# A change to a kernel

A Trainium2 kernel in Tile. Each change is traced through the code before it is run; then its result is given, and at the end why.

## The inputs

The reference program's inputs, by name, type and shape:

~~~text
x: float32 [4, 1024, 256]
ctx_1024: float32 [4, 77, 256]
_lenS2: int32 [4]
L0_attn_ln_w: float32 [256]
L0_attn_ln_b: float32 [256]
L0_attn_Wq: float32 [256, 256]
L0_attn_Wk: float32 [256, 256]
L0_attn_Wv: float32 [256, 512]
L0_attn_conv_q: float32 [256, 4]
L0_attn_conv_k: float32 [256, 4]
L0_attn_conv_v: float32 [512, 4]
L0_attn_Wb: float32 [256, 4]
L0_attn_Wa: float32 [256, 4]
L0_attn_A_log: float32 [4]
L0_attn_dt_bias: float32 [4]
L0_attn_Wg: float32 [256, 512]
L0_attn_norm_w: float32 [128]
L0_attn_Wo: float32 [512, 256]
L0_xattn_Wq: float32 [256, 1024]
L0_xattn_Wk: float32 [256, 1024]
L0_xattn_Wv: float32 [256, 1024]
L0_xattn_Wo: float32 [1024, 256]
L0_xattn_q_norm_w: float32 [64]
L0_xattn_k_norm_w: float32 [64]
L0_ffn_router_w: float32 [8, 256]
L0_ffn_gate_w: float32 [8, 256, 512]
L0_ffn_gate_b: float32 [8, 512]
L0_ffn_up_w: float32 [8, 256, 512]
L0_ffn_up_b: float32 [8, 512]
L0_ffn_down_w: float32 [8, 512, 256]
L0_ffn_down_b: float32 [8, 256]
~~~

## The kernel

This version passes the check below. Parts that the changes do not touch are left out, as marked.

~~~python
from contextlib import ExitStack
import numpy as np
import concourse.bass as bass
import concourse.tile as tile
from concourse import mybir
from concourse._compat import with_exitstack
F32 = mybir.dt.float32
I32 = mybir.dt.int32
AF = mybir.ActivationFunctionType
ALU = mybir.AluOpType
AX = mybir.AxisListType
PSUM = bass.MemoryType.PSUM
P = 128
B, T, D = 4, 1024, 256
NS = T // P
KC = D // P
H, HK, HV = 4, 64, 128
DV = H * HV
NCH = (2 * D + DV) // P
NQK = 2 * D // P
KCONV = 4
HALO = KCONV - 1
XH, XD, SC = 16, 64, 77
XC = XH * XD // P
# ... lines 25 to 31 stand in the diff
EW = 2 * KC * FF + FC * D
B_G, B_U, B_D = 0, NE * FF, 2 * NE * FF
C_LNW, C_LNB = 0, KC
C_CONV = 2 * KC
C_XQ = C_CONV + NCH * KCONV
C_XK = C_XQ + 1
C_GB = C_XK + 1
C_UB = C_GB + NE * FC
# ... lines 40 to 68 stand in the diff
    narrow[:, N_HEAD : N_HEAD + 2] = k // XD == np.arange(2)
# ... lines 70 to 76 stand in the diff
    nc = tc.nc
    mm = nc.tensor.matmul
    def bc(ap, shape):
        return ap.to_broadcast(shape)
    const = ctx.enter_context(tc.tile_pool(name="const", bufs=1))
    keep = ctx.enter_context(tc.tile_pool(name="keep", bufs=1))
    ps_pool = ctx.enter_context(tc.tile_pool(name="ps", bufs=8, space=PSUM))
    def bank(name):
        return ps_pool.tile([P, 512], F32, tag="bank", name=name)
    sq = const.tile([P, NSQ, P], F32, name="sq")
    nc.sync.dma_start(out=sq, in_=a["consts"])
    nw = const.tile([P, NNARROW], F32, name="nw")
    nc.sync.dma_start(out=nw, in_=a["narrow"])
    cols = const.tile([P, NCOLS], F32, name="cols")
    nc.sync.dma_start(out=cols, in_=a["cols"])
    rows = const.tile([P, NROWS], F32, name="rows")
    nc.sync.dma_start(out=rows, in_=a["rows"])
    ident, le, gt, nge, ones = (sq[:, n, :] for n in (K_ID, K_LE, K_GT, K_NGE, K_ONE))
    rw = const.tile([P, KC, NE], F32, name="rw")
# ... lines 96 to 101 stand in the diff
        nc.sync.dma_start(out=xt, in_=a["x"][:, i * P : (i + 1) * P, :].rearrange("b p d -> p b d"))
        xs.append(xt)
    xg = tc.dram_tile([NROW, D], F32, name="xg")
    yg = tc.dram_tile([NT * P, D], F32, name="yg")
    bd = tc.dram_tile([2 * NE * FC, P], F32, name="bd")
    pbr = bank("pbr")
    nc.tensor.transpose(pbr[0 : 2 * NE * FC, 0:P], cols[:, C_GB:NCOLS], ident)
    br = const.tile([2 * NE * FC, P], F32, name="br")
    nc.vector.tensor_copy(br, pbr[0 : 2 * NE * FC, 0:P])
# ... lines 111 to 119 stand in the diff
    def rsqrt(pool, src, n, eps, scale, name):
        r = pool.tile([P, n], F32, tag=name, name=name, bufs=4)
        nc.vector.tensor_scalar(r, src, scale, eps, ALU.mult, ALU.add)
        nc.gpsimd.tensor_tensor(r, r, nhalf[:, :n], ALU.pow)
        return r
    def layernorm(pool, dst, src, name):
        st = pool.tile([P, 6], F32, tag=f"st{name}", name=f"st{name}", bufs=4)
        mv = pool.tile([P, 2], F32, tag=f"mv{name}", name=f"mv{name}", bufs=4)
        nc.vector.bn_stats(st, src)
        nc.vector.bn_aggr(mv, st)
        r = rsqrt(pool, mv[:, 1:2], 1, EPS, 1.0, f"rs{name}")
        nc.vector.tensor_scalar(dst, src, mv[:, 0:1], r, ALU.subtract, ALU.mult)
    def interleave(*gens):
        gens = list(gens)
        while gens:
            for g in list(gens):
                if next(g, gens) is gens:
                    gens.remove(g)
# ... lines 138 to 144 stand in the diff
    off = 0
    for name, n in (("L0_attn_Wq", D), ("L0_attn_Wk", D), ("L0_attn_Wv", DV)):
        nc.scalar.dma_start(
            out=wqkv[:, :, off : off + n], in_=a[name].rearrange("(c p) n -> p c n", p=P)
        )
        off += n
    nc.scalar.dma_start(out=wba, in_=a["wba"].rearrange("(c p) n -> p c n", p=P))
    wg = wp.tile([P, KC, DV], F32, name="wg")
# ... lines 153 to 170 stand in the diff
            layernorm(slab, n, xs[i][:, b, :], "a")
            nrm.append(n)
        for c in range(KC):
            pt = bank("pt")
            for b in range(B):
                nc.tensor.transpose(
                    pt[:, b * P : (b + 1) * P], nrm[b][:, c * P : (c + 1) * P], ident
# ... lines 178 to 185 stand in the diff
                ALU.add,
            )
        pb = bank("pb")
        pba = pb[:, 0 : B * 2 * H].rearrange("p (b n) -> p b n", b=B)
        for b in range(B):
# ... lines 191 to 197 stand in the diff
                )
        yield
        def small(name):
            return slab.tile([P, B, H], F32, tag=name, name=name)
        beta, za, u, s, s2, p, g = (small(n) for n in ("beta", "za", "u", "s", "s2", "p", "g"))
        nc.scalar.activation(beta, pba[:, :, 0:H], AF.Exp, scale=-1.0)
        nc.vector.tensor_tensor(
            za,
            pba[:, :, H : 2 * H],
            bc(rows[:, R_DT : R_DT + H].unsqueeze(1), [P, B, H]),
            ALU.add,
        )
        nc.vector.tensor_scalar_add(beta, beta, 1.0)
        nc.vector.reciprocal(beta, beta)
        nc.vector.scalar_tensor_tensor(u, za, -1.0, za, ALU.mult, ALU.max)
        nc.scalar.activation(u, u, AF.Exp, scale=-1.0)
        nc.vector.tensor_scalar_add(s, u, 2.0)
        nc.vector.reciprocal(s, s)
# ... lines 216 to 223 left out
        nc.vector.tensor_tensor(g, g, bc(nega.unsqueeze(1), [P, B, H]), ALU.mult)
        nc.vector.tensor_scalar_max(g, g, -1e30)
        pd = bank("pd")
        for n, m in enumerate((le, gt, ones)):
            mm(
                pd[:, n * B * H : (n + 1) * B * H],
                lhsT=m,
                rhs=g.rearrange("p b h -> p (b h)"),
                start=True,
                stop=True,
            )
# ... lines 235 to 463 stand in the diff
            mm(
                po[:, h * HV : (h + 1) * HV],
                lhsT=bp[:, h, 1, :],
                rhs=y[:, h, :],
                start=False,
                stop=h == H - 1,
            )
        pst = bank("pst")
        for h in range(H):
# ... lines 473 to 493 stand in the diff
        osq = work("sqr", [P, H, HV], bufs=3)
# ... lines 495 to 568 stand in the diff
    kbd = xk.tile([P, XC, B, 2 * SC], F32, name="kbd")
    nc.gpsimd.memset(kbd, 0.0)
    vs = xk.tile([SC, B, XH * XD], F32, name="vs")
    ctx_scope = ExitStack()
    cp = ctx_scope.enter_context(tc.tile_pool(name="cp", bufs=2))
    cx = cp.tile([SC, B, D], F32, name="cx", bufs=1)
    nc.sync.dma_start(out=cx, in_=a["ctx_1024"].rearrange("b s d -> s b d"))
    leni = cp.tile([P, B], I32, name="leni", bufs=1)
# ... lines 577 to 580 left out
    nc.vector.tensor_scalar(alive, lens[:SC], nw[:SC, N_PART : N_PART + 1], None, ALU.is_gt)
    bias = xk.tile([P, B, SC], F32, name="bias")
    for b in range(B):
        nc.vector.tensor_scalar(
            bias[:, b, :], nw[:, N_POS : N_POS + SC], lens[:, b : b + 1], -1e9, ALU.is_ge, ALU.mult
        )
    wqk = xk.tile([P, 1], F32, name="wqk")
    nc.vector.tensor_tensor(wqk, cols[:, C_XQ : C_XQ + 1], cols[:, C_XK : C_XK + 1], ALU.mult)
    cT = cp.tile([P, KC, B * SC], F32, name="cT", bufs=1)
    for c in range(KC):
        pt = bank("pc")
        for b in range(B):
            nc.tensor.transpose(
                pt[:, b * SC : (b + 1) * SC], cx[:, b, c * P : (c + 1) * P], ident[:SC, :SC]
            )
        nc.vector.tensor_copy(cT[:, c, :], pt[:, 0 : B * SC])
    def context(b):
        def projected(w, j):
            ps = bank("pkv")
            for kc in range(KC):
                mm(
                    ps[:SC, :],
                    lhsT=cT[:, kc, b * SC : (b + 1) * SC],
                    rhs=w[:, kc, j * 512 : (j + 1) * 512],
                    start=kc == 0,
                    stop=kc == KC - 1,
                )
            return ps[:SC, :]
        for j in range(2):
            pv = projected(xwv, j)
            yield
            nc.scalar.copy(vs[:, b, j * 512 : (j + 1) * 512], pv)
        for j in range(2):
            pk = projected(xwk, j)
            yield
            pk3 = pk.rearrange("p (h d) -> p h d", d=XD)
            ksq = cp.tile([SC, XH // 2, XD], F32, tag="ksq", name="ksq")
            nc.scalar.activation(ksq, pk3, AF.Square)
            ks = cp.tile([SC, XH // 2], F32, tag="ks", name="ks")
            nc.vector.tensor_reduce(ks, ksq, AX.X, ALU.add)
            kr = cp.tile([SC, XH // 2], F32, tag="kr", name="kr")
            nc.vector.tensor_scalar(kr, ks, 1.0 / XD, EPS, ALU.mult, ALU.add)
            nc.gpsimd.tensor_tensor(kr, kr, nhalf[:SC, : XH // 2], ALU.pow)
            nc.gpsimd.tensor_scalar_mul(kr, kr, alive[:, b : b + 1])
            kn = cp.tile([SC, XH // 2, XD], F32, tag="kn", name="kn", bufs=4)
            nc.vector.tensor_tensor(kn, pk3, bc(kr.unsqueeze(2), [SC, XH // 2, XD]), ALU.mult)
            yield
            pt = bank("pkt")
            for c in range(4):
                nc.tensor.transpose(
                    pt[:, c * SC : (c + 1) * SC],
                    kn[:, 2 * c : 2 * c + 2, :].rearrange("p h d -> p (h d)"),
                    ident[:SC, :SC],
                )
            yield
            for q in range(2):
                r = slice(q * XD, (q + 1) * XD)
                nc.vector.tensor_scalar_mul(
                    kbd[r, 4 * j : 4 * j + 4, b, q * SC : (q + 1) * SC],
                    pt[r, 0 : 4 * SC].rearrange("p (c s) -> p c s", s=SC),
                    wqk[r],
                )
    interleave(*(context(b) for b in range(B)))
    ctx_scope.close()
    xkv_scope.close()
    xq = x_scope.enter_context(tc.tile_pool(name="xq", bufs=2))
    def queries(i, t):
        xT = xp.tile([P, KC, B * P], F32, tag="xT", name="xT", bufs=1)
        for c in range(KC):
            pt = bank("pxt")
            for b in range(B):
                nc.tensor.transpose(
                    pt[:, b * P : (b + 1) * P], xs[i][:, b, c * P : (c + 1) * P], ident
                )
            yield
            nc.scalar.copy(xT[:, c, :], pt)
        t["qT"] = qT = xq.tile([P, XC, B * P], F32, tag="qT", name="qT")
        pss = bank("pss")
        for c in range(XC):
            pp = bank("pq")
            for kc in range(KC):
                mm(
                    pp,
                    lhsT=xwq[:, kc, c * P : (c + 1) * P],
                    rhs=xT[:, kc, :],
                    start=kc == 0,
                    stop=kc == KC - 1,
                )
            yield
            nc.scalar.copy(qT[:, c, :], pp)
            qsq = xp.tile([P, B * P], F32, tag="qsq", name="qsq")
            nc.scalar.activation(qsq, pp, AF.Square)
            yield
            for b in range(B):
                mm(
                    pss[:, b * XH + 2 * c : b * XH + 2 * c + 2],
                    lhsT=qsq[:, b * P : (b + 1) * P],
                    rhs=nw[:, N_HEAD : N_HEAD + 2],
# ... lines 679 to 681 left out
        ss = xp.tile([P, B, XH], F32, tag="qss", name="qss")
        nc.vector.tensor_copy(ss.rearrange("p b h -> p (b h)"), pss[:, 0 : B * XH])
        t["ss"] = ss
    def attend(i, b, t):
        rq = rsqrt(xp, t["ss"][:, b, :], XH, XD * EPS, 1.0, "rq")
        sc = xq.tile([P, XH, SC], F32, tag="sc", name="sc", bufs=4)
        for c0, n in ((0, 3), (3, 3), (6, 2)):
            ps = bank("psc")
            for c in range(c0, c0 + n):
                mm(
# ... lines 692 to 697 left out
            yield
            nc.vector.tensor_tensor(
                sc[:, 2 * c0 : 2 * (c0 + n), :],
                ps[:, 0 : n * 2 * SC].rearrange("p (h s) -> p h s", s=SC),
                bc(rq[:, 2 * c0 : 2 * (c0 + n)].unsqueeze(2), [P, 2 * n, SC]),
                ALU.mult,
            )
        nc.gpsimd.tensor_tensor(sc, sc, bc(bias[:, b : b + 1, :], [P, XH, SC]), ALU.add)
        yield
        top = xp.tile([P, XH], F32, tag="top", name="top", bufs=4)
        nc.vector.tensor_reduce(top, sc, AX.X, ALU.max)
        nc.vector.tensor_tensor(sc, sc, bc(top.unsqueeze(2), [P, XH, SC]), ALU.subtract)
        nc.scalar.activation(sc, sc, AF.Exp)
        yield
        den = xp.tile([P, XH], F32, tag="den", name="den", bufs=4)
        nc.vector.tensor_reduce(den, sc, AX.X, ALU.add)
        nc.vector.reciprocal(den, den)
        nc.gpsimd.tensor_tensor(sc, sc, bc(den.unsqueeze(2), [P, XH, SC]), ALU.mult)
        yield
        oT = xp.tile([P, XC, P], F32, tag="oT", name="oT", bufs=4)
        for g in range(4):
            pt = bank("pat")
            for h in range(4):
                nc.tensor.transpose(pt[:SC, h * P : (h + 1) * P], sc[:, 4 * g + h, :], ident)
            yield
            aT = xp.tile([SC, 4, P], F32, tag="aT", name="aT", bufs=3)
            if g % 2:
                nc.scalar.copy(aT.rearrange("p h t -> p (h t)"), pt[:SC, :])
            else:
                nc.vector.tensor_copy(aT.rearrange("p h t -> p (h t)"), pt[:SC, :])
            po = bank("pav")
            for h in range(4):
                r = slice((h % 2) * XD, (h % 2 + 1) * XD)
                mm(
                    po[r, (h // 2) * P : (h // 2 + 1) * P],
                    lhsT=vs[:, b, (4 * g + h) * XD : (4 * g + h + 1) * XD],
# ... lines 734 to 737 left out
            yield
            nc.scalar.copy(oT[:, 2 * g : 2 * g + 2, :].rearrange("p c t -> p (c t)"), po[:, 0 : 2 * P])
        px = bank("pxo")
        for c in range(XC):
            mm(px[:, 0:D], lhsT=oT[:, c, :], rhs=xwo[:, c, :], start=c == 0, stop=c == XC - 1)
        yield
        x2 = xp.tile([P, D], F32, tag="x2", name="x2")
        nc.vector.tensor_tensor(x2, xs[i][:, b, :], px[:, 0:D], ALU.add)
        layernorm(xp, xs[i][:, b, :], x2, "c")
    t = [{} for _ in range(NS)]
    interleave(queries(0, t[0]))
    for i in range(NS):
        ahead = [queries(i + 1, t[i + 1])] if i + 1 < NS else []
        interleave(*ahead, *(attend(i, b, t[i]) for b in range(B)))
    x_scope.close()
    xw_scope.close()
    ek = ctx.enter_context(tc.tile_pool(name="ek", bufs=1))
    r_scope = ExitStack()
    rp = r_scope.enter_context(tc.tile_pool(name="rp", bufs=1, side="right"))
    wall = ek.tile([P, NE * EW], F32, name="wall")
    for e in range(NE):
        for off, n, w in ((0, "gate_w", FF), (KC * FF, "up_w", FF), (2 * KC * FF, "down_w", D)):
# ... lines 760 to 764 left out
    ball = ek.tile([P, B_D + NE * D], F32, name="ball")
    nc.scalar.dma_start(out=ball[:, 0:B_D].rearrange("p (n c) -> p n c", c=P), in_=bc(bd.rearrange("(o n) c -> o n c", o=1), [P, 2 * NE * FC, P]))
    nc.scalar.dma_start(out=ball[:, B_D:], in_=bc(a["L0_ffn_down_b"].rearrange("(o e) d -> o (e d)", o=1), [P, NE * D]))
    def tiles():
        def t(name, shape, dt=F32):
            return rp.tile(shape, dt, name=name)
        full = t("full", [P, NE, T * B // P])
        nt, upto = t("nt", [P, NE]), t("upto", [P, NE])
        steps = nw[:, N_STEP : N_STEP + T * B // P].unsqueeze(1)
        count = t("count", [P, NE])
        nc.vector.tensor_tensor(count, free, nw[:, N_FREE : N_FREE + NE], ALU.subtract)
        nc.vector.tensor_tensor(
            full, bc(count.unsqueeze(2), [P, NE, T * B // P]), bc(steps, [P, NE, T * B // P]), ALU.is_gt
        )
        nc.vector.tensor_reduce(nt, full, AX.X, ALU.add)
        sq8 = t("sq8", [P, NE, NE])
        lt = nw[:, N_LT : N_LT + NE * NE].rearrange("p (e j) -> p e j", e=NE)
        nc.vector.tensor_tensor(sq8, bc(nt.unsqueeze(1), [P, NE, NE]), lt, ALU.mult)
        nc.vector.tensor_reduce(upto, sq8, AX.X, ALU.add)
        nc.vector.tensor_tensor(upto, upto, nt, ALU.add)
        past = t("past", [P, NT, NE])
        number = bc(nw[:, N_STEP : N_STEP + NT].unsqueeze(2), [P, NT, NE])
        nc.vector.scalar_tensor_tensor(
            past, number, 1.0 / P, bc(upto.unsqueeze(1), [P, NT, NE]), ALU.mult, ALU.is_ge
        )
        ex_, row = t("tex", [P, NT]), t("trow", [P, NT])
        nc.vector.tensor_reduce(ex_, past, AX.X, ALU.add)
        nc.vector.tensor_tensor(past, past, bc(nt.unsqueeze(1), [P, NT, NE]), ALU.mult)
        nc.vector.tensor_reduce(row, past, AX.X, ALU.add)
        nc.vector.scalar_tensor_tensor(
            row, row, -1.0 * P, nw[:, N_STEP : N_STEP + NT], ALU.mult, ALU.add
# ... lines 796 to 798 left out
        ei, ri = (ek.tile([P, NT], I32, name=n) for n in ("ei", "ri"))
        nc.vector.tensor_copy(ei, ex_)
        nc.vector.tensor_copy(ri, row)
        n = NS * B * 2
        flat = at.rearrange("p i b k -> p (i b k)")
        gap = t("gap", [P, n, NE])
        behind = nw[:, N_FREE : N_FREE + NE]
        nc.vector.tensor_scalar(nt, nt, 1.0 * P, -1.0 * STRIDE, ALU.mult, ALU.add)
        nc.vector.scalar_tensor_tensor(
            gap, bc(flat.unsqueeze(2), [P, n, NE]), -1.0 * STRIDE, bc(behind.unsqueeze(1), [P, n, NE]), ALU.add, ALU.is_gt
# ... lines 809 to 815 left out
    slots, found = (ek.tile([P, NS, B, 2], I32, name=n) for n in ("slots", "found"))
    at = ek.tile([P, NS, B, 2], F32, name="at")
# ... lines 818 to 820 left out
    def route(i):
        xT = rp.tile([P, KC, B * P], F32, tag="xT", name="xT3")
        for c in range(KC):
            pt = bank("pet")
# ... lines 825 to 829 left out
        pr = bank("pr")
# ... lines 831 to 840 left out
        pw = rp.tile([P, B, NE], F32, tag="pw", name="pw")
# ... lines 842 to 850 left out
        big, same = (rp.tile([P, B, NE, NE], F32, tag=n, name=n) for n in ("big", "same"))
# ... lines 852 to 872 left out
        both = sel[:, 2].rearrange("p b e -> p (b e)")
# ... lines 874 to 915 left out
    ep = ctx.enter_context(tc.tile_pool(name="ep", bufs=2))
# ... lines 917 to 926 left out
    def turned(j):
        t = st[j]
        pt = bank("pmx")
# ... lines 930 to 933 left out
    def hidden(j):
# ... lines 935 to 939 left out
        pg, pu = bank("pgt"), bank("pup")
# ... lines 941 to 949 left out
        sg = ep.tile([P, FF], F32, tag="sg", name="sge", bufs=2)
# ... lines 951 to 955 left out
    def turn_h(j):
        t = st[j]
        pt = bank("pmh")
# ... lines 959 to 978 left out
        for step, ahead in ((fetch, 3), (hidden, 0), (turn_h, -1), (turned, 1), (down, -1)):
# ... lines 980 to 1016 left out
def _laid_out(inputs):
# ... lines 1018 to 1021 left out
    cols = np.concatenate(
        [
# ... lines 1024 to 1026 left out
            np.tile(g["L0_xattn_q_norm_w"], P // XD).reshape(P, 1),
            np.tile(g["L0_xattn_k_norm_w"], P // XD).reshape(P, 1),
# ... lines 1029 to 1036 left out
    arrays["rows"] = np.tile(row[None, :], (P, 1))
# ... lines 1038 to 1056 left out
~~~

## The check

Each version is built for the chip and then run in the instruction-level simulator with its race detector on. The run must end, and the outputs must be finite and agree with the reference within bounds. A version can fail by a data race, a semaphore race, a deadlock, NaN or inf, wrong values, a read of memory that it has not written, or a refusal by the build. The simulator fills memory that was never written with NaN and refuses most reads of bytes that still belong to an earlier tile. Tile gives a tile its slot at its first write; tiles of one tag take their slots in the order in which the code first writes them, while other ready work may be reordered; a deadlock over slots is found when the kernel is built.

## Change 1, to the kernel above

~~~diff
--- before.py
+++ after.py
@@ -25,7 +25,8 @@
 NE, FF = 8, 512
 FC = FF // P
 EPS = 1e-5
-LEVELS = (2, 4, 8, 16, 32, 64)
+Q = 32
+NQ = P // Q
 NT = (2 * B * T + NE * (P - 1)) // P
 STRIDE = B * T
 NROW = NE * STRIDE + NE * P
@@ -40,29 +41,23 @@
 NCOLS = C_UB + NE * FC
 R_ALOG, R_DT, R_NW = 0, H, 2 * H
 NROWS = 2 * H + HV
-K_ID, K_LE, K_GT, K_NGE, K_ONE, K_M1, K_M1T = range(7)
-K_LEV = 7
-NSQ = K_LEV + len(LEVELS)
+K_ID, K_LE, K_GT, K_NGE, K_ONE = range(5)
+NSQ = 5
 N_POS, N_PART, N_HEAD = 0, SC, SC + 1
 N_LT = N_HEAD + 2
 N_FREE = N_LT + NE * NE
 N_STEP = N_FREE + NE
-NNARROW = N_STEP + max(NT, B * T // P)
+N_UNIT = N_STEP + max(NT, B * T // P)
+NNARROW = N_UNIT + Q * Q // 2
 def _consts():
     k = np.arange(P)[:, None]
     c = np.arange(P)[None, :]
-    def level(m):
-        return (k // m == c // m + 1) & ((c // m) % 2 == 0)
     sq = np.zeros((NSQ, P, P), np.float32)
     sq[K_ID] = k == c
     sq[K_LE] = k <= c
     sq[K_GT] = k > c
     sq[K_NGE] = -1.0 * (c >= k)
     sq[K_ONE] = 1.0
-    sq[K_M1] = level(1)
-    sq[K_M1T] = level(1).T
-    for n, m in enumerate(LEVELS):
-        sq[K_LEV + n] = level(m)
     narrow = np.zeros((P, NNARROW), np.float32)
     narrow[:, N_POS : N_POS + SC] = np.arange(SC)
     narrow[:, N_PART] = np.arange(P)
@@ -70,7 +65,10 @@
     e = np.arange(NE)
     narrow[:, N_LT : N_LT + NE * NE] = (e[None, :] < e[:, None]).reshape(-1)
     narrow[:, N_FREE : N_FREE + NE] = e * STRIDE - 1
-    narrow[:, N_STEP:] = np.arange(NNARROW - N_STEP) * P
+    narrow[:, N_STEP:N_UNIT] = np.arange(N_UNIT - N_STEP) * P
+    unit = np.eye(Q, dtype=np.float32).reshape(Q // 2, 2, Q)
+    narrow[: P // 2, N_UNIT:] = unit[:, 0].reshape(-1)
+    narrow[P // 2 :, N_UNIT:] = unit[:, 1].reshape(-1)
     return np.ascontiguousarray(sq.transpose(1, 0, 2)), narrow
 @with_exitstack
 def kernel_body(ctx: ExitStack, tc: tile.TileContext, a: dict, out: bass.AP):
@@ -96,6 +94,8 @@
     nc.scalar.dma_start(out=rw, in_=a["rwT"].rearrange("(c p) e -> p c e", p=P))
     nhalf = const.tile([P, XH], F32, name="nhalf")
     nc.gpsimd.memset(nhalf, -0.5)
+    phalf = const.tile([P, B], F32, name="phalf")
+    nc.gpsimd.memset(phalf, 0.5)
     xs = []
     for i in range(NS):
         xt = keep.tile([P, B, D], F32, tag=f"xs{i}", name=f"xs{i}")
@@ -111,9 +111,16 @@
     nc.sync.dma_start(out=bd, in_=br)
     zero = const.tile([P, 1, D], F32, name="zero")
     nc.gpsimd.memset(zero, 0.0)
+    ab = tc.dram_tile([2 * NQ * B * H, Q * Q], F32, name="ab")
+    ub = tc.dram_tile([2 * B * P, H * P], F32, name="ub")
+    for j in range(2):
+        nc.scalar.dma_start(
+            out=ub[j * B * P : (j + 1) * B * P, :].rearrange("(p r) (c d) -> p (r c) d", p=P, d=D),
+            in_=bc(zero, [P, B * H * P // D, D]),
+        )
     def clear(i):
         n = NROW // NS
-        nc.sync.dma_start(
+        nc.scalar.dma_start(
             out=xg[i * n : (i + 1) * n, :].rearrange("(p r) d -> p r d", p=P),
             in_=bc(zero, [P, n // P, D]),
         )
@@ -138,7 +145,7 @@
     scan_scope, proj_scope = ExitStack(), ExitStack()
     wp = scan_scope.enter_context(tc.tile_pool(name="dw", bufs=1))
     wk = scan_scope.enter_context(tc.tile_pool(name="dwk", bufs=2))
-    slab = scan_scope.enter_context(tc.tile_pool(name="dslab", bufs=3))
+    slab = scan_scope.enter_context(tc.tile_pool(name="dslab", bufs=2))
     pj = proj_scope.enter_context(tc.tile_pool(name="pj", bufs=1, side="right"))
     wqkv = pj.tile([P, KC, NCH * P], F32, name="wqkv")
     wba = pj.tile([P, KC, 2 * H], F32, name="wba")
@@ -153,18 +160,50 @@
     nc.scalar.dma_start(out=wg, in_=a["L0_attn_Wg"].rearrange("(c p) n -> p c n", p=P))
     wo = wp.tile([P, H, D], F32, name="wo")
     nc.scalar.dma_start(out=wo, in_=a["L0_attn_Wo"].rearrange("(h p) n -> p h n", p=P))
+    pnw = bank("pnw")
+    nc.tensor.transpose(pnw[:, 0:P], rows[:, R_NW : R_NW + HV], ident)
+    nwc = wp.tile([P, 1], F32, name="nwc")
+    nc.vector.tensor_scalar_mul(nwc, pnw[:, 0:1], HV**0.5)
+    nc.vector.tensor_scalar_mul(
+        wo.rearrange("p h n -> p (h n)"), wo.rearrange("p h n -> p (h n)"), nwc
+    )
     nega = pj.tile([P, H], F32, name="nega")
     nc.scalar.activation(nega, rows[:, R_ALOG : R_ALOG + H], AF.Exp)
     nc.vector.tensor_scalar(nega, nega, 1e30, -1.0, ALU.min, ALU.mult)
     state = []
     for b in range(B):
-        s = wp.tile([P, 2, 2 * HV], F32, tag=f"state{b}", name=f"state{b}")
+        s = wp.tile([P, 2, HV], F32, tag=f"state{b}", name=f"state{b}")
         nc.gpsimd.memset(s, 0.0)
         state.append(s)
-    halo = pj.tile([P, NCH, B, HALO], F32, name="halo")
-    nc.gpsimd.memset(halo, 0.0)
+    before = []
+    def convolve(dst, c, nT):
+        w0 = C_CONV + c * KCONV
+        for j in range(2):
+            pp = bank("pp")
+            for kc in range(KC):
+                mm(
+                    pp[:, 0 : 2 * (HALO + P)],
+                    lhsT=wqkv[:, kc, c * P : (c + 1) * P],
+                    rhs=nT[:, kc, 2 * j : 2 * j + 2, :].rearrange("p b t -> p (b t)"),
+                    start=kc == 0,
+                    stop=kc == KC - 1,
+                )
+            yield
+            pre = pp[:, 0 : 2 * (HALO + P)].rearrange("p (b t) -> p b t", b=2)
+            ch = dst[:, 2 * j : 2 * j + 2, :]
+            nc.scalar.activation(ch, pre[:, :, 0:P], AF.Identity, scale=cols[:, w0 : w0 + 1])
+            for n in range(1, KCONV):
+                nc.vector.scalar_tensor_tensor(
+                    ch, pre[:, :, n : n + P], cols[:, w0 + n : w0 + n + 1], ch, ALU.mult, ALU.add
+                )
+        nc.scalar.activation(dst, dst, AF.Silu)
     def project(i, made):
-        nT = slab.tile([P, KC, B * P], F32, tag="nT", name="nT")
+        nT = slab.tile([P, KC, B, HALO + P], F32, tag="nT", name="nT")
+        if i:
+            nc.gpsimd.tensor_copy(nT[:, :, :, 0:HALO], before[-1][:, :, :, P:])
+        else:
+            nc.gpsimd.memset(nT[:, :, :, 0:HALO], 0.0)
+        before.append(nT)
         nrm = []
         for b in range(B):
             n = pj.tile([P, D], F32, tag="nrm", name="nrm", bufs=4)
@@ -178,8 +217,8 @@
                 )
             yield
             nc.vector.tensor_scalar(
-                nT[:, c, :],
-                pt,
+                nT[:, c, :, HALO:],
+                pt.rearrange("p (b t) -> p b t", b=B),
                 cols[:, C_LNW + c : C_LNW + c + 1],
                 cols[:, C_LNB + c : C_LNB + c + 1],
                 ALU.mult,
@@ -191,7 +230,7 @@
             for kc in range(KC):
                 mm(
                     pba[:, b, :],
-                    lhsT=nT[:, kc, b * P : (b + 1) * P],
+                    lhsT=nT[:, kc, b, HALO:],
                     rhs=wba[:, kc, :],
                     start=kc == 0,
                     stop=kc == KC - 1,
@@ -235,229 +274,264 @@
         yield
         ex = slab.tile([P, 3, B, H], F32, tag="ex", name="ex")
         nc.scalar.activation(ex.rearrange("p n b h -> p (n b h)"), pd[:, 0 : 3 * B * H], AF.Exp)
-        nb, cw, cd = (small(n) for n in ("nb", "cw", "cd"))
-        nc.vector.tensor_scalar_mul(nb, beta, -1.0)
-        nc.vector.tensor_scalar_mul(cw, ex[:, 0], -1.0)
-        nc.vector.tensor_tensor(cd, ex[:, 1], beta, ALU.mult)
         el = slab.tile([P, B, 2], F32, tag="el", name="el")
         whole = ex[:, 2].rearrange("p b (r q) -> p b r q", q=2)
         for par in range(2):
             h0 = par * HK
             nc.vector.tensor_copy(el[h0 : h0 + HK], whole[h0 : h0 + HK, :, :, par])
-        chans = []
-        for c in range(NCH):
-            pp = bank("pp")
-            for kc in range(KC):
-                mm(
-                    pp,
-                    lhsT=wqkv[:, kc, c * P : (c + 1) * P],
-                    rhs=nT[:, kc, :],
-                    start=kc == 0,
-                    stop=kc == KC - 1,
-                )
-            yield
-            pre = pj.tile([P, B, HALO + P], F32, tag="pre", name="pre", bufs=2)
-            nc.gpsimd.tensor_copy(pre[:, :, 0:HALO], halo[:, c])
-            nc.scalar.copy(pre[:, :, HALO:], pp.rearrange("p (b t) -> p b t", b=B))
-            nc.gpsimd.tensor_copy(halo[:, c], pre[:, :, P : P + HALO])
-            ch = pj.tile([P, B, P], F32, tag=f"ch{c}", name="ch", bufs=2)
-            w0 = C_CONV + c * KCONV
-            nc.vector.tensor_scalar_mul(ch, pre[:, :, 0:P], cols[:, w0 : w0 + 1])
-            for j in range(1, KCONV):
-                nc.vector.scalar_tensor_tensor(
-                    ch, pre[:, :, j : j + P], cols[:, w0 + j : w0 + j + 1], ch, ALU.mult, ALU.add
-                )
-            nc.scalar.activation(ch, ch, AF.Silu)
-            chans.append(ch)
-        made.update(nT=nT, chans=chans, g=g, ex=ex, nb=nb, cw=cw, cd=cd, el=el)
+        qw = slab.tile([P, B, 2, H], F32, tag="qw", name="qw")
+        nc.vector.tensor_copy(qw[:, :, 0, :], ex[:, 0])
+        nc.vector.tensor_scalar_mul(qw[:, :, 1, :], ex[:, 0], -1.0)
+        kq = [slab.tile([P, 2, B, P], F32, tag=f"kq{r}", name="kq") for r in range(2)]
+        pss = bank("pss")
+        for r in range(2):
+            for n in range(2):
+                yield from convolve(kq[r][:, n], (1 - n) * 2 + r, nT)
+                sqr = wk.tile([P, B, P], F32, tag="sqr", name="sqr", bufs=3)
+                nc.scalar.activation(sqr, kq[r][:, n], AF.Square)
+                yield
+                for b in range(B):
+                    o = (n * B + b) * H + 2 * r
+                    mm(
+                        pss[:, o : o + 2],
+                        lhsT=sqr[:, b, :],
+                        rhs=nw[:, N_HEAD : N_HEAD + 2],
+                        start=True,
+                        stop=True,
+                    )
+        yield
+        eq, rk, ik, nb, cd = (small(n) for n in ("eq", "rk", "ik", "nb", "cd"))
+        both = pss[:, 0 : 2 * B * H].rearrange("p (n b h) -> p n b h", n=2, b=B)
+        nc.vector.tensor_scalar(eq, both[:, 1], 1e-6, EPS * HV * HK, ALU.add, ALU.mult)
+        nc.vector.tensor_scalar_add(ik, both[:, 0], 1e-6)
+        nc.vector.reciprocal(rk, ik)
+        nc.gpsimd.tensor_tensor(ik, ik, bc(phalf.unsqueeze(2), [P, B, H]), ALU.pow)
+        nc.vector.scalar_tensor_tensor(nb, beta, -1.0, rk, ALU.mult, ALU.mult)
+        nc.vector.scalar_tensor_tensor(cd, ex[:, 1], -1.0, nb, ALU.mult, ALU.mult)
+        made.update(nT=nT, kq=kq, g=g, nb=nb, cd=cd, ik=ik, eq=eq, el=el, qw=qw)
+    def values(made):
+        made["v"] = v = [slab.tile([P, B, P], F32, tag=f"v{c}", name="v") for c in range(H)]
+        for c in range(H):
+            yield from convolve(v[c], NQK + c, made["nT"])
     def work(name, shape, **kw):
         return wk.tile(shape, F32, tag=name, name=name, **kw)
-    def scale(dst, src, by, n):
-        nc.gpsimd.tensor_tensor(dst, src, bc(by.unsqueeze(2), [P, H, n]), ALU.mult)
-    def prepare(b, made, t):
-        g, ex, chans = made["g"], made["ex"], made["chans"]
-        pt = bank("ptok")
-        for c in range(NQK):
-            nc.tensor.transpose(pt[:, c * P : (c + 1) * P], chans[c][:, b, :], ident)
+    def prepare(i, b, made, t):
+        g, kq = made["g"], made["kq"]
         ee = work("ee", [P, H, 2, P])
         nc.gpsimd.tensor_tensor(
             ee[:, :, 1, :], bc(le.unsqueeze(1), [P, H, P]), bc(g[:, b, :].unsqueeze(2), [P, H, P]), ALU.mult
         )
         yield
-        pt3 = pt.rearrange("p (h d) -> p h d", d=HK)
-        sqr = work("sqr", [P, 2 * H, HK], bufs=3)
-        nc.scalar.activation(sqr, pt3, AF.Square)
-        ss = slab.tile([P, 2 * H], F32, tag="ss", name="ss", bufs=4)
-        nc.vector.tensor_reduce(ss, sqr, AX.X, ALU.add)
-        rr = rsqrt(slab, ss, 2 * H, 1e-6, 1.0, "rr")
-        nc.gpsimd.tensor_scalar_mul(rr[:, 0:H], rr[:, 0:H], HK**-0.5)
         pe = bank("pe")
         mm(pe, lhsT=gt, rhs=ee[:, :, 1, :], start=True, stop=True)
         nc.scalar.activation(ee[:, :, 0, :], pe.rearrange("p (h t) -> p h t", h=H), AF.Exp)
-        scale(ee[:, :, 0, :], ee[:, :, 0, :], made["nb"][:, b, :], P)
         nc.gpsimd.tensor_tensor(
             ee[:, :, 1, :], ee[:, :, 0, :], bc(nge.unsqueeze(1), [P, H, P]), ALU.mult
         )
         yield
-        qk = work("qk", [P, 2 * H, HK])
-        nc.vector.tensor_tensor(qk, pt3, bc(rr.unsqueeze(2), [P, 2 * H, HK]), ALU.mult)
-        t["kw"], t["kd"] = work("kw", [P, H, HK], bufs=4), work("kd", [P, H, HK], bufs=4)
-        qd = work("qd", [P, H, HK], bufs=3)
-        scale(qd, qk[:, :H], ex[:, 0, b, :], HK)
-        scale(t["kw"], qk[:, H:], made["cw"][:, b, :], HK)
-        scale(t["kd"], qk[:, H:], made["cd"][:, b, :], HK)
+        t["bp"] = bp = work("bp", [P, H, 2, P], bufs=6)
+        for par in range(2):
+            h0 = slice(par * HK, (par + 1) * HK)
+            pk = bank("pk")
+            for r in range(2):
+                mm(
+                    pk[:, r * 2 * P : (r + 1) * 2 * P],
+                    lhsT=kq[r][h0, 0, b, :],
+                    rhs=kq[r][h0, :, b, :],
+                    start=True,
+                    stop=True,
+                )
+            yield
+            for r in range(2):
+                h = 2 * r + par
+                nc.vector.scalar_tensor_tensor(
+                    bp[:, h],
+                    pk[:, r * 2 * P : (r + 1) * 2 * P].rearrange("p (n t) -> p n t", n=2),
+                    made["nb"][:, b, h : h + 1],
+                    ee[:, h],
+                    ALU.mult,
+                    ALU.mult,
+                )
+        for j in range(NQ):
+            r0 = ((i % 2) * NQ + j) * B * H + b * H
+            nc.sync.dma_start(
+                out=ab[r0 : r0 + H, :].rearrange("h (s t) -> s h t", s=Q),
+                in_=bp[j * Q : (j + 1) * Q, :, 0, j * Q : (j + 1) * Q],
+            )
+    def blocks(i, parts):
+        n = NQ * B * H
+        am = slab.tile([P, Q, Q], F32, tag="am", name="am", bufs=1)
+        for half in range(2):
+            nc.sync.dma_start(
+                out=am[half * n : (half + 1) * n].rearrange("p s t -> p (s t)"),
+                in_=ab[(i % 2) * n : (i % 2 + 1) * n, :],
+            )
+        ut = slab.tile([P, Q // 2, Q], F32, tag="ut", name="ut", bufs=1)
+        pr = slab.tile([P, Q // 2, Q], F32, tag="pr", name="pr", bufs=1)
+        nc.gpsimd.tensor_copy(ut.rearrange("p r t -> p (r t)"), nw[:, N_UNIT:])
+        yield
+        for k in range(Q - 1):
+            r, w = k // 2 + 1, Q - 1 - k
+            nc.vector.tensor_tensor(
+                pr[:, :r, :w],
+                bc(ut[:, :r, k : k + 1], [P, r, w]),
+                bc(am[:, k : k + 1, k + 1 :], [P, r, w]),
+                ALU.mult,
+            )
+            nc.vector.tensor_tensor(
+                ut[:, :r, k + 1 :], ut[:, :r, k + 1 :], pr[:, :r, :w], ALU.add
+            )
+            if k % 4 == 3:
+                yield
+        base = (i % 2) * B * P
+        whole = ub[base : base + B * P, :].rearrange(
+            "(b j r q) (h c) -> q j b h r c", b=B, j=NQ, q=2, h=H
+        )
+        for j in range(NQ):
+            for half in range(2):
+                p0 = half * n + j * B * H
+                for b in range(B):
+                    nc.sync.dma_start(
+                        out=whole[half, j, b, :, :, j * Q : (j + 1) * Q],
+                        in_=ut[p0 + b * H : p0 + (b + 1) * H],
+                    )
+        for b in range(B):
+            parts[b]["tt"] = tt = work("tt", [P, H, P], bufs=5)
+            nc.sync.dma_start(
+                out=tt.rearrange("p h t -> p (h t)"), in_=ub[base + b * P : base + (b + 1) * P, :]
+            )
+    def invert(t):
+        bp, tt = t["bp"], t["tt"]
+        pw = bank("pw")
+        for h in range(H):
+            nc.tensor.transpose(pw[:, h * P : (h + 1) * P], tt[:, h, :], ident)
+        yield
+        tr = work("tr", [P, H, P])
+        nc.scalar.copy(tr.rearrange("p h t -> p (h t)"), pw)
+        lo, hi = slice(0, Q), slice(Q, 2 * Q)
+        early, late = (slice(0, Q), slice(2 * Q, 3 * Q)), (slice(Q, 2 * Q), slice(3 * Q, P))
+        pl = bank("pl")
+        for h in range(H):
+            for e, l in zip(early, late):
+                mm(
+                    pl[l, h * Q : (h + 1) * Q],
+                    lhsT=bp[e, h, 0, l],
+                    rhs=tr[e, h, e],
+                    start=True,
+                    stop=True,
+                )
+        yield
+        p1 = work("p1", [P, H, P], bufs=3)
+        for n, l in enumerate(late):
+            (nc.scalar.copy if n else nc.vector.tensor_copy)(
+                p1[l, :, 0:Q], pl[l, 0 : H * Q].rearrange("p (h t) -> p h t", h=H)
+            )
+        pu = bank("pu")
+        for h in range(H):
+            for e, l in zip(early, late):
+                mm(
+                    pu[e, h * Q : (h + 1) * Q],
+                    lhsT=p1[l, h, 0:Q],
+                    rhs=tt[l, h, l],
+                    start=True,
+                    stop=True,
+                )
+            mm(pu[hi, h * Q : (h + 1) * Q], lhsT=tt[hi, h, hi], rhs=p1[hi, h, 0:Q], start=True, stop=True)
+        yield
+        pu3 = pu[:, 0 : H * Q].rearrange("p (h t) -> p h t", h=H)
+        nc.vector.tensor_copy(tr[hi, :, lo], pu3[hi])
+        for n, (e, l) in enumerate(zip(early, late)):
+            (nc.vector.tensor_copy if n else nc.scalar.copy)(tt[e, :, l], pu3[e])
+        e, l = slice(0, P // 2), slice(P // 2, P)
+        pl = bank("pl")
+        for h in range(H):
+            mm(pl[l, h * HK : (h + 1) * HK], lhsT=bp[e, h, 0, l], rhs=tr[e, h, e], start=True, stop=True)
+        yield
+        nc.vector.tensor_copy(p1[l, :, 0:HK], pl[l, 0 : H * HK].rearrange("p (h t) -> p h t", h=H))
+        pu = bank("pu")
+        for h in range(H):
+            mm(pu[e, h * HK : (h + 1) * HK], lhsT=p1[l, h, 0:HK], rhs=tt[l, h, l], start=True, stop=True)
+        yield
+        nc.vector.tensor_copy(tt[e, :, l], pu[e, 0 : H * HK].rearrange("p (h t) -> p h t", h=H))
+    def scan(i, b, made, t):
+        tt, bp, nT, kq = t["tt"], t["bp"], made["nT"], made["kq"]
+        pt = bank("ptok")
+        for n in range(2):
+            for r in range(2):
+                c = 2 * n + r
+                nc.tensor.transpose(pt[:, c * P : (c + 1) * P], kq[r][:, 1 - n, b, :], ident)
         pv = bank("pv")
         for c in range(H):
-            nc.tensor.transpose(pv[:, c * P : (c + 1) * P], chans[NQK + c][:, b, :], ident)
-        yield
-        t["vt"] = work("vt", [P, H, HV], bufs=4)
-        nc.scalar.copy(t["vt"].rearrange("p h v -> p (h v)"), pv)
-        pq = bank("pq")
-        for r in range(2):
-            for n, h0 in enumerate((H, 0)):
-                nc.tensor.transpose(
-                    pq[:, (2 * r + n) * P : (2 * r + n + 1) * P],
-                    qk[:, h0 + 2 * r : h0 + 2 * r + 2, :].rearrange("p h d -> p (h d)"),
-                    ident,
-                )
-        yield
-        kqT = work("kqT", [P, 2, 2, P])
-        nc.scalar.copy(kqT.rearrange("p r n t -> p (r n t)"), pq)
+            nc.tensor.transpose(pv[:, c * P : (c + 1) * P], made["v"][c][:, b, :], ident)
+        yield
+        qk = work("qk", [P, 2 * H, HK])
+        nc.vector.tensor_tensor(
+            qk,
+            pt.rearrange("p (h d) -> p h d", d=HK),
+            bc(made["qw"][:, b].rearrange("p n h -> p (n h)").unsqueeze(2), [P, 2 * H, HK]),
+            ALU.mult,
+        )
+        kd, vt = work("kd", [P, H, HK]), work("vt", [P, H, HV])
+        for h in range(H):
+            nc.scalar.activation(
+                kd[:, h], pt[:, (H + h) * HK : (H + h + 1) * HK], AF.Identity,
+                scale=made["cd"][:, b, h : h + 1],
+            )
+            nc.scalar.activation(
+                vt[:, h], pv[:, h * HV : (h + 1) * HV], AF.Identity,
+                scale=made["ik"][:, b, h : h + 1],
+            )
         pqd = bank("pqd")
         for r in range(2):
             nc.tensor.transpose(
                 pqd[:, r * P : (r + 1) * P],
-                qd[:, 2 * r : 2 * r + 2, :].rearrange("p h d -> p (h d)"),
+                qk[:, 2 * r : 2 * r + 2, :].rearrange("p h d -> p (h d)"),
                 ident,
             )
-        yield
-        t["qdT"] = work("qdT", [P, 2, P], bufs=4)
-        nc.scalar.copy(t["qdT"].rearrange("p r t -> p (r t)"), pqd[:, 0 : 2 * P])
-        t["bp"] = bp = work("bp", [P, H, 2, P], bufs=4)
-        for par in range(2):
-            h0 = par * HK
-            pk = bank("pk")
-            for r in range(2):
-                mm(
-                    pk[:, r * 2 * P : (r + 1) * 2 * P],
-                    lhsT=kqT[h0 : h0 + HK, r, 0, :],
-                    rhs=kqT[h0 : h0 + HK, r, :, :].rearrange("p n t -> p (n t)"),
-                    start=True,
-                    stop=True,
-                )
-            yield
-            nc.vector.tensor_tensor(
-                bp.rearrange("p (r q) n t -> p r q (n t)", q=2)[:, :, par, :],
-                pk.rearrange("p (r x) -> p r x", r=2),
-                ee.rearrange("p (r q) n t -> p r q (n t)", q=2)[:, :, par, :],
-                ALU.mult,
-            )
-    def invert(t):
-        bp = t["bp"]
-        pw = bank("pw")
-        for h in range(H):
-            nc.tensor.transpose(pw[:, h * P : (h + 1) * P], bp[:, h, 0, :], ident)
-        tr = work("tr", [P, H, P], bufs=4)
-        t["tt"] = tt = work("tt", [P, H, P], bufs=4)
-        ib = bc(ident.unsqueeze(1), [P, H, P])
-        m1, m1t = (bc(sq[:, n, :].unsqueeze(1), [P, H, P]) for n in (K_M1, K_M1T))
-        nc.gpsimd.tensor_tensor(tt, bp[:, :, 0, :], m1t, ALU.mult)
-        nc.gpsimd.tensor_tensor(tt, tt, ib, ALU.add)
-        yield
-        nc.vector.tensor_tensor(tr, pw.rearrange("p (h t) -> p h t", h=H), m1, ALU.mult)
-        nc.vector.tensor_tensor(tr, tr, ib, ALU.add)
-        for n, m in enumerate(LEVELS):
-            def half(x, k, m=m):
-                return x.rearrange("p h (j k m) -> p h j k m", k=2, m=m)[:, :, :, k, :]
-            pl = bank("pl")
-            for h in range(H):
-                mm(
-                    pl[:, h * HK : (h + 1) * HK],
-                    lhsT=bp[:, h, 0, :],
-                    rhs=half(tr, 0)[:, h],
-                    start=True,
-                    stop=True,
-                )
-            p1 = work("p1", [P, H, P], bufs=4)
-            nc.gpsimd.memset(half(p1, 1), 0.0)
-            yield
-            mask = half(sq[:, K_LEV + n : K_LEV + n + 1, :], 0)
-            nc.vector.tensor_tensor(
-                half(p1, 0),
-                pl[:, 0 : H * HK].rearrange("p (h j m) -> p h j m", h=H, m=m),
-                bc(mask, [P, H, HK // m, m]),
-                ALU.mult,
-            )
-            pu = bank("pu")
-            for h in range(H):
-                if m < P // 2:
-                    mm(
-                        pu[:, h * HK : (h + 1) * HK],
-                        lhsT=tt[:, h, :],
-                        rhs=half(p1, 0)[:, h],
-                        start=True,
-                        stop=True,
-                    )
-                mm(
-                    pu[:, (H + h) * HK : (H + h + 1) * HK],
-                    lhsT=p1[:, h, :],
-                    rhs=half(tt, 1)[:, h],
-                    start=True,
-                    stop=True,
-                )
-            yield
-            for k, x in ((0, tr), (1, tt)):
-                if k == 1 or m < P // 2:
-                    nc.vector.tensor_tensor(
-                        half(x, k),
-                        half(x, k),
-                        pu[:, k * H * HK : (k + 1) * H * HK].rearrange(
-                            "p (h j m) -> p h j m", h=H, m=m
-                        ),
-                        ALU.add,
-                    )
-    def scan(i, b, made, t):
-        tt, bp, nT = t["tt"], t["bp"], made["nT"]
         pwt = bank("pwt")
         for h in range(H):
             h0 = (h % 2) * HK
             mm(
                 pwt[h0 : h0 + HK, (h // 2) * P : (h // 2 + 1) * P],
-                lhsT=t["kw"][:, h, :],
+                lhsT=qk[:, H + h, :],
                 rhs=tt[:, h, :],
                 start=True,
                 stop=True,
             )
         yield
-        wt = work("qd", [P, 2, P], bufs=3)
+        qdT = work("qdT", [P, 2, P])
+        nc.scalar.copy(qdT.rearrange("p r t -> p (r t)"), pqd[:, 0 : 2 * P])
+        wt = work("wt", [P, 2, P])
         nc.scalar.copy(wt.rearrange("p r t -> p (r t)"), pwt[:, 0 : 2 * P])
         py = bank("py")
         for h in range(H):
             mm(
                 py[:, h * HV : (h + 1) * HV],
                 lhsT=tt[:, h, :],
-                rhs=t["vt"][:, h, :],
+                rhs=vt[:, h, :],
                 start=h == 0,
                 stop=False,
             )
-        for r in range(2):
+        for h in range(H):
+            h0 = slice((h % 2) * HK, (h % 2 + 1) * HK)
             mm(
-                py[:, r * 2 * HV : (r + 1) * 2 * HV],
-                lhsT=wt[:, r, :],
-                rhs=state[b][:, r, :],
+                py[:, h * HV : (h + 1) * HV],
+                lhsT=wt[h0, h // 2, :],
+                rhs=state[b][h0, h // 2, :],
                 start=False,
-                stop=r == 1,
-            )
-        yield
-        y = work("p1", [P, H, HV], bufs=4)
+                stop=h == H - 1,
+            )
+        yield
+        y = work("y", [P, H, HV])
         nc.vector.tensor_copy(y.rearrange("p h v -> p (h v)"), py)
         po = bank("po")
-        for r in range(2):
+        for h in range(H):
+            h0 = slice((h % 2) * HK, (h % 2 + 1) * HK)
             mm(
-                po[:, r * 2 * HV : (r + 1) * 2 * HV],
-                lhsT=t["qdT"][:, r, :],
-                rhs=state[b][:, r, :],
-                start=r == 0,
+                po[:, h * HV : (h + 1) * HV],
+                lhsT=qdT[h0, h // 2, :],
+                rhs=state[b][h0, h // 2, :],
+                start=h == 0,
                 stop=False,
             )
         for h in range(H):
@@ -473,21 +547,15 @@
             h0 = (h % 2) * HK
             mm(
                 pst[h0 : h0 + HK, (h // 2) * HV : (h // 2 + 1) * HV],
-                lhsT=t["kd"][:, h, :],
+                lhsT=kd[:, h, :],
                 rhs=y[:, h, :],
                 start=True,
                 stop=True,
             )
-        for h in range(H):
-            r, q = h // 2, h % 2
-            s = state[b][q * HK : (q + 1) * HK, r, q * HV : (q + 1) * HV]
+        for r in range(2):
+            s = state[b][:, r, :]
             nc.vector.scalar_tensor_tensor(
-                s,
-                s,
-                made["el"][q * HK : (q + 1) * HK, b, r : r + 1],
-                pst[q * HK : (q + 1) * HK, r * HV : (r + 1) * HV],
-                ALU.mult,
-                ALU.add,
+                s, s, made["el"][:, b, r : r + 1], pst[:, r * HV : (r + 1) * HV], ALU.mult, ALU.add
             )
         yield
         po3 = po.rearrange("p (h v) -> p h v", h=H)
@@ -495,74 +563,69 @@
         nc.scalar.activation(osq, po3, AF.Square)
         so = slab.tile([P, H], F32, tag="so", name="so", bufs=4)
         nc.vector.tensor_reduce(so, osq, AX.X, ALU.add)
-        ro = rsqrt(slab, so, H, EPS, 1.0 / HV, "ro")
+        nc.vector.tensor_tensor(so, so, made["eq"][:, b, :], ALU.add)
+        nc.gpsimd.tensor_tensor(so, so, nhalf[:, :H], ALU.pow)
         yield
         pg = bank("pg")
         for kc in range(KC):
             mm(
                 pg,
-                lhsT=nT[:, kc, b * P : (b + 1) * P],
+                lhsT=nT[:, kc, b, HALO:],
                 rhs=wg[:, kc, :],
                 start=kc == 0,
                 stop=kc == KC - 1,
             )
         sg = work("sqr", [P, H, HV], bufs=3)
         nc.scalar.activation(sg, pg.rearrange("p (h v) -> p h v", h=H), AF.Silu)
-        nc.gpsimd.tensor_tensor(
-            sg, sg, bc(rows[:, R_NW : R_NW + HV].unsqueeze(1), [P, H, HV]), ALU.mult
-        )
-        og = work("tr", [P, H, HV], bufs=4)
-        nc.vector.tensor_tensor(og, po3, bc(ro.unsqueeze(2), [P, H, HV]), ALU.mult)
+        og = work("og", [P, H, HV])
+        nc.vector.tensor_tensor(og, po3, bc(so.unsqueeze(2), [P, H, HV]), ALU.mult)
         nc.gpsimd.tensor_tensor(og, og, sg, ALU.mult)
         yield
         pot = bank("pot")
         for h in range(H):
             nc.tensor.transpose(pot[:, h * P : (h + 1) * P], og[:, h, :], ident)
         yield
-        ot = work("tt", [P, H, P], bufs=4)
+        ot = work("ot", [P, H, P])
         nc.scalar.copy(ot.rearrange("p h t -> p (h t)"), pot)
         px = bank("px")
         for h in range(H):
             mm(px[:, 0:D], lhsT=ot[:, h, :], rhs=wo[:, h, :], start=h == 0, stop=h == H - 1)
         yield
-        x1 = work("qd", [P, D], bufs=3)
+        x1 = work("x1", [P, D], bufs=1)
         nc.vector.scalar_tensor_tensor(x1, xs[i][:, b, :], 2.0, px[:, 0:D], ALU.mult, ALU.add)
         layernorm(slab, xs[i][:, b, :], x1, "b")
     made = [{} for _ in range(NS)]
     parts = [[{} for _ in range(B)] for _ in range(NS)]
-    def ready(i, b):
-        while "chans" not in made[i]:
-            yield
-        yield from prepare(b, made[i], parts[i][b])
-    def turn(i, b):
-        if i >= 0:
-            yield from scan(i, b, made[i], parts[i][b])
-        if i + 1 < NS:
-            yield from ready(i + 1, b)
+    def scans(i, *batches):
+        return [scan(i, b, made[i], parts[i][b]) for b in batches]
     interleave(project(0, made[0]))
-    interleave(*(ready(0, b) for b in (0, 1)))
+    interleave(*(prepare(0, b, made[0], parts[0][b]) for b in range(B)))
+    interleave(blocks(0, parts[0]), values(made[0]))
     for i in range(NS):
         clear(i)
-        ahead = [project(i + 1, made[i + 1])] if i + 1 < NS else []
-        interleave(*(invert(parts[i][b]) for b in (0, 1)), *(turn(i - 1, b) for b in (2, 3)), *ahead)
         if i + 1 == NS:
             break
-        interleave(*(invert(parts[i][b]) for b in (2, 3)), *(turn(i, b) for b in (0, 1)))
+        n = i + 1
+        interleave(*(invert(parts[i][b]) for b in range(B)), project(n, made[n]))
+        interleave(*(prepare(n, b, made[n], parts[n][b]) for b in range(B)), *scans(i, 0, 1))
+        interleave(blocks(n, parts[n]), *scans(i, 2, 3), values(made[n]))
     proj_scope.close()
     xw_scope, xkv_scope = ExitStack(), ExitStack()
-    xw = xw_scope.enter_context(tc.tile_pool(name="xw", bufs=1, side="right"))
     xkv = xkv_scope.enter_context(tc.tile_pool(name="xkv", bufs=1, side="right"))
+    xwk = xkv.tile([P, KC, XH * XD], F32, name="xwk")
+    xwv = xkv.tile([P, KC, XH * XD], F32, name="xwv")
+    def xload(w, n):
+        nc.sync.dma_start(out=w, in_=a[f"L0_xattn_{n}"].rearrange("(c p) n -> p c n", p=P))
+    xload(xwk, "Wk")
+    xload(xwv, "Wv")
+    interleave(*(invert(parts[i][b]) for b in range(B)))
+    interleave(*scans(i, 0, 1, 2, 3))
+    scan_scope.close()
+    xw = xw_scope.enter_context(tc.tile_pool(name="xw", bufs=1))
     xwq = xw.tile([P, KC, XH * XD], F32, name="xwq")
     xwo = xw.tile([P, XC, D], F32, name="xwo")
-    xwk = xkv.tile([P, KC, XH * XD], F32, name="xwk")
-    xwv = xkv.tile([P, KC, XH * XD], F32, name="xwv")
-    for w, n in ((xwk, "Wk"), (xwv, "Wv"), (xwq, "Wq"), (xwo, "Wo")):
-        nc.sync.dma_start(
-            out=w, in_=a[f"L0_xattn_{n}"].rearrange("(c p) n -> p c n", p=P)
-        )
-    interleave(*(invert(parts[i][b]) for b in (2, 3)), *(turn(i, b) for b in (0, 1)))
-    interleave(*(turn(i, b) for b in (2, 3)))
-    scan_scope.close()
+    xload(xwq, "Wq")
+    xload(xwo, "Wo")
     x_scope = ExitStack()
     xk = x_scope.enter_context(tc.tile_pool(name="xk", bufs=1))
     xp = x_scope.enter_context(tc.tile_pool(name="xp", bufs=2))
~~~

### Trace

1. The diff, hunk by hunk.
- Constants: `Q = 32`, `NQ = 4`. `sq` drops to 5 squares; `nw` gains 512 columns at `N_UNIT`.
- `phalf` [128, 4] is new. DRAM tiles `ab` [32, 1024] and `ub` [1024, 512] are new; `ub` is zeroed; `clear` moves to the scalar queue.
- `slab` goes from 3 to 2 bufs. `wo` is scaled by `nwc` through bank `pnw`.
- `state` shrinks to [128, 2, 128]. `halo` goes; `nT` becomes [128, 2, 4, 131]; `convolve` reads bank `pp`.
- `project` makes `kq`, `qw`, `pss`, `eq`, `ik`, `nb`, `cd`. `values` makes `v0..v3`.
- `prepare` keeps `ee` (no `bufs` given), `pe`, `pk`; `bp` gets 6 bufs and is stored to `ab`.
- `blocks` is new (`am`, `ut`, `pr`, `ub`, `tt` with 5 bufs). `invert` uses 32- and 64-row matmuls.
- `scan` uses 64-row matmuls into `py` and `po`, with new tags `qk`, `kd`, `vt`, `qdT`, `wt`, `y`, `og`, `ot`, `x1`.
- The schedule interleaves four `prepare` generators; `xw` opens after `scan_scope.close()`.

2. SBUF space, per partition, at the peak where `xkv` is open beside the scan pools.
- `const`: 2560 + 2940 + 408 + 544 + 64 + 64 + 16 + 512 + 1024 = 8132. The 2940 is `nw`: `NT` = 71, `N_UNIT` = 223, 735 columns.
- `keep`: 32768. `wp`: 12292. `xkv`: 16384.
- `wk` in KiB: sqr 6, ee 8, bp 24, tt 10, tr 4, p1 6, qk 4, kd 2, vt 4, qdT 2, wt 2, y 4, og 4, ot 4, x1 1. That is 85 KiB = 87040.
- `slab`: nT 8384, kq 16384, v 16384, am/ut/pr 8192, small tags about 2700, together about 52050.
- Sum: about 208670 bytes, against about 208 KiB = 212992 usable by the Trainium skill, "SBUF — State Buffer". Some 4300 bytes remain for padding, so the printed tiles fit.

3. `convolve` and the halo. `pp[:, 0 : 2 * (HALO + P)]` is 262 columns, inside one bank. The widest read is `pre[:, :, 3:131]`, inside 131. Columns 0:3 of `nT` come from the memset at i = 0 and from `before[-1][:, :, :, P:]` later; those are columns 128:131, written by `nT[:, c, :, HALO:]`. With 2 slots, `nT` of slab n needs slab n−2 released. Its last readers, `scans(n-2, 2, 3)` and the halo copy, stand earlier in the code. Each tap has one PSUM tensor input, `pre`; `ch` is in SBUF. Both questions close.

4. `project(0)` banks. `pss` stays open through the last three of the four `convolve` calls, each taking two `pp` banks that are read and freed at once. Columns `o` run from 0 to (4+3)·4+2+2 = 32, and `both` reads 0:32, all written. At most a few of the 8 banks are live, so this generator finishes.

5. The first `interleave(*(prepare(0, b, ...) for b in range(B)))`, by rounds. `work` allocates from `wk`, whose `bufs=2`, and `ee = work("ee", [P, H, 2, P])` passes no override. Tag `ee` has 2 slots.
- Round 1: gpsimd writes `ee[:, :, 1, :]` for b = 0, 1, 2, 3. ee0 and ee1 take the slots; ee2 and ee3 need a release.
- Round 2: `mm(pe, lhsT=gt, rhs=ee[:, :, 1, :])` gives first writes pe0, pe1, pe2, pe3 of tag `bank`.
- Round 3: pk(b0, par 0), pk(b1, par 0), pk(b2, par 0), pk(b3, par 0).
- Round 4: the `scalar_tensor_tensor` for par 0, then pk(b, par 1).
- Round 5: the `scalar_tensor_tensor` for par 1, which reads `ee[:, h]` for h = 1, 3.

6. Can ee2 obtain a slot? It needs ee0 or ee1 released. The last reader of ee0 is the round-5 instruction, which also reads pk(b0, par 1); the round-4 one reads pk(b0, par 0). All banks come from `ps_pool.tile([P, 512], F32, tag="bank", ...)`, one tag, and tiles of one tag are first written in code order. So pk(b0, par 0) is first written after pe2. The write of pe2 reads ee2. The chain is: ee2 write → pe2 → pk(b0, par 0) → reader of ee0 → release of ee0 → ee2 write. The same holds through ee1, since pk(b1, par 0) also follows pe2. Free banks do not help: the obstacle is the order within the tag, not the count. The removed schedule ran `ready(0, b) for b in (0, 1)` and `turn` for two batches at a time, matching the 2 slots; that pairing went with the removed lines. The cycle stands on slab 0, on every schedule.

7. `bp` with 6 bufs. At slab 0 four tiles fit. In the loop, four tiles of slab i are live; the new b = 0, 1 take the two spare slots and b = 2, 3 need `scans(i, 0, 1)` to reach `po`. Those banks stand later than pk(b2, par 1), but that matmul does not need `bp`, so the count of banks decides. This point lies behind step 6 and is left open.

8. `ab`, `blocks`, `ub`. Rows `r0` = j·16 + b·4 for i = 0 cover 0:64, and 64:128 for odd i. That disagrees with step 1: 2·4·4·4 = 128, so `ab` is [128, 1024] and the rows fit. `am` loads the 64 rows into both halves. At k = 0, r = 1, w = 31; at k = 30, r = 16, w = 1; both lie inside `ut` [128, 16, 32]. `ub` off-diagonal blocks come from the zeroing DMAs and are never overwritten, so `tt` is loaded whole from written bytes.

9. `invert`. `tr` is copied whole from `pw`. `p1[l, :, 0:Q]` is written on 32:64 and 96:128 before its reads there, and `p1[64:128, :, 0:HK]` before the last `pu`. Matmuls from row tiles 0 and 64 share bank `pl`, writing quadrants 1 and 3.

10. `scan`, banks `py` and `po`. `lhsT=wt[h0, h // 2, :]` alternates partitions 0:64 and 64:128, and each matmul writes all 128 partitions of one bank. The Trainium skill, "PSUM — Partial Sum Buffer", states that different row tiles must not write one bank × quadrant together and that software must order them. No other engine's instruction stands between h = 0 and h = 1. This is a second fault, a bank conflict, met only at run time. The flags are sound: `start=h == 0` clears the bits once and the columns are disjoint.

11. The last `interleave(*scans(i, 0, 1, 2, 3))` runs four scans on 2-slot tags. qk2 needs qk0 released by pqd0 and pwt0, which stand before pqd2 in code, while round 1 already claims all 8 banks for `ptok` and `pv`. ptok0 and pv0 free without a new bank, so that entry can move; the later rounds are not followed.

12. Weighing. The slot cycle of step 6 between tags `ee` and `bank` follows from printed lines, holds on every schedule, and is found when the kernel is built, before any instruction is simulated. The row-tile conflict of step 10 ranks second, as it needs a run. Space is tight but fits by step 2. The forecast is a deadlock reported by the build at the first four-way `prepare`.

Verdict before the run: it deadlocks (chance of passing: 6 in 100).

### Result

The version deadlocked.

~~~text
DeadlockException: Deadlock detected!
Tile ut_1272 (needed by I-1274, InstTensorCopy from kernel.py::371) is waiting for a slot of tag 'ut' (without tag= or offset=, a tile's tag is its name) of pool 'dslab' (bufs=1); all of that tag's slots are held by ut_434.
Tile nrm_1658 (needed by I-1666, InstTensorScalarPtr from kernel.py::138) is waiting for a slot of tag 'nrm' (without tag= or offset=, a tile's tag is its name) of pool 'pj' (bufs=4); all of that tag's slots are held by nrm_626, nrm_635, nrm_644, nrm_653.
Tile mva_2692 (needed by I-2694, InstBNStatsAggregate from kernel.py::136) is waiting for a slot of tag 'mva' (without tag= or offset=, a tile's tag is its name) of pool 'dslab' (bufs=4); all of that tag's slots are held by mva_1660, mva_1669, mva_1678, mva_1687.
Tile sta_3723 (needed by I-3725, InstBNStats from kernel.py::135) is waiting for a slot of tag 'sta' (without tag= or offset=, a tile's tag is its name) of pool 'dslab' (bufs=4); all of that tag's slots are held by sta_2691, sta_2700, sta_2709, sta_2718.
Tile ee_351 (needed by I-352, InstTensorTensor from kernel.py::321) is waiting for a slot of tag 'ee' (without tag= or offset=, a tile's tag is its name) of pool 'dwk' (bufs=2); all of that tag's slots are held by ee_347, ee_349.
If the tiles on a line above must be live at the same time, raise bufs= for their tag or give some of them another tag.
  line 1116, in kernel: with tile.TileContext(nc) as tc:
~~~

## Why change 1 failed

Another version passed the same check. Against the failing version (the hunks that bear on the fault; 3 others are left out):

~~~diff
--- before.py
+++ after.py
@@ -1,4 +1,5 @@
 from contextlib import ExitStack
+from itertools import chain
 import numpy as np
 import concourse.bass as bass
 import concourse.tile as tile
@@ -512,26 +513,24 @@
                 start=h == 0,
                 stop=False,
             )
-        for h in range(H):
-            h0 = slice((h % 2) * HK, (h % 2 + 1) * HK)
+        for r in range(2):
             mm(
-                py[:, h * HV : (h + 1) * HV],
-                lhsT=wt[h0, h // 2, :],
-                rhs=state[b][h0, h // 2, :],
+                py[:, r * 2 * HV : (r + 1) * 2 * HV],
+                lhsT=wt[:, r, :],
+                rhs=state[b][:, r, :],
                 start=False,
-                stop=h == H - 1,
+                stop=r == 1,
             )
         yield
         y = work("y", [P, H, HV])
         nc.vector.tensor_copy(y.rearrange("p h v -> p (h v)"), py)
         po = bank("po")
-        for h in range(H):
-            h0 = slice((h % 2) * HK, (h % 2 + 1) * HK)
+        for r in range(2):
             mm(
-                po[:, h * HV : (h + 1) * HV],
-                lhsT=qdT[h0, h // 2, :],
-                rhs=state[b][h0, h // 2, :],
-                start=h == 0,
+                po[:, r * 2 * HV : (r + 1) * 2 * HV],
+                lhsT=qdT[:, r, :],
+                rhs=state[b][:, r, :],
+                start=r == 0,
                 stop=False,
             )
         for h in range(H):
@@ -591,23 +592,29 @@
         for h in range(H):
             mm(px[:, 0:D], lhsT=ot[:, h, :], rhs=wo[:, h, :], start=h == 0, stop=h == H - 1)
         yield
-        x1 = work("x1", [P, D], bufs=1)
+        x1 = work("kd", [P, D])
         nc.vector.scalar_tensor_tensor(x1, xs[i][:, b, :], 2.0, px[:, 0:D], ALU.mult, ALU.add)
         layernorm(slab, xs[i][:, b, :], x1, "b")
     made = [{} for _ in range(NS)]
     parts = [[{} for _ in range(B)] for _ in range(NS)]
     def scans(i, *batches):
         return [scan(i, b, made[i], parts[i][b]) for b in batches]
+    def prepared(i):
+        gens = [prepare(i, b, made[i], parts[i][b]) for b in range(B)]
+        return [chain(*gens[n::2]) for n in range(2)]
+    def inverted(i):
+        gens = [invert(parts[i][b]) for b in range(B)]
+        return [chain(*gens[n::2]) for n in range(2)]
     interleave(project(0, made[0]))
-    interleave(*(prepare(0, b, made[0], parts[0][b]) for b in range(B)))
+    interleave(*prepared(0))
     interleave(blocks(0, parts[0]), values(made[0]))
     for i in range(NS):
         clear(i)
         if i + 1 == NS:
             break
         n = i + 1
-        interleave(*(invert(parts[i][b]) for b in range(B)), project(n, made[n]))
-        interleave(*(prepare(n, b, made[n], parts[n][b]) for b in range(B)), *scans(i, 0, 1))
+        interleave(*inverted(i), project(n, made[n]))
+        interleave(*prepared(n), *scans(i, 0, 1))
         interleave(blocks(n, parts[n]), *scans(i, 2, 3), values(made[n]))
     proj_scope.close()
     xw_scope, xkv_scope = ExitStack(), ExitStack()
~~~

The message reports a slot deadlock at build: `ee_351` waits for tag `ee` (`bufs=2`), held by `ee_347` and `ee_349`. `ee = work("ee", [P, H, 2, P])` takes the two slots of `wk`, while `interleave(*(prepare(0, b, ...) for b in range(B)))` opens four.

The deciding rule is Tile's, as the check states it: tiles of one tag are first written in code order. Every bank has `tag="bank"`. Batch 2's `pe` reads the third `ee` and precedes the `pk` banks of batches 0 and 1. Their `ee` is released only after the `scalar_tensor_tensor` reading `pk` and `ee[:, h]`. The message does not print the bank link; it follows from the code. The `ut`, `nrm`, `mva` and `sta` waits are likely downstream.

The original had the same `ee` line, protected by preparing two batches at a time. The repair's `prepared(i)`, with `chain(*gens[n::2])`, starts batch 2 after batch 0 and batch 3 after batch 1. Two `ee` tiles are live, a cure.

The trace's second fault, alternating 64-row matmuls into `py` and `po`, was not run. The passing version lacks it, using `lhsT=wt[:, r, :]` and `lhsT=qdT[:, r, :]` over 128 rows.

On a chip. The build stops while the instructions are being ordered, so no program exists and nothing reaches a chip.

The trace in hindsight. The forecast was right. Step 6 decided it, on the rounds of step 5, and the message names the same tag and two holders. Step 1 was false in "`ab` [32, 1024]": `2 * NQ * B * H` = 128 rows, as step 8 corrected. Step 1 also calls `qk`, `kd`, `vt` and `qdT` new tags, but the original already used those tags in `prepare`; the change moves them into `scan`. Step 2's printed sums recount, but its fit rests on the guess "small tags about 2700" and on unknown padding; the message reports no lack of space. The result settles neither step 7 (`bp` slots) nor step 11 (four scans), since the `ee` cycle comes first. Step 10's bank conflict was not run.

To carry over. When a change raises the number of generators passed to `interleave`, count the live tiles of each tag against its `bufs`, including tags that take the pool default. For an overflowing tag, check whether its release needs a bank that is first written after a bank fed by the waiting tile.
